# Rebalancing the Vector and Scalar engines in a fused cross-attention and MoE kernel: layer-norm scaling, PSUM evacuation, routing steps and the step timetable

A Trainium2 kernel in Tile, reviewed for correctness before it was run.

## The reference

~~~python
import numpy as np
import jax
import jax.numpy as jnp
def _softmax(x, axis=-1):
    return jax.nn.softmax(x, axis=axis)
def _gelu(x):
    return jax.nn.gelu(x, approximate=True)
def _silu(x):
    return jax.nn.silu(x)
def _sigmoid(x):
    return jax.nn.sigmoid(x)
def _layernorm(x, axis=-1, eps=1e-05):
    m = jnp.mean(x, axis=axis, keepdims=True)
    v = jnp.var(x, axis=axis, keepdims=True)
    return (x - m) / jnp.sqrt(v + eps)
def _scatter_add(tgt, idx, src, axis=0):
    return tgt.at[idx].add(src)
def _segment_sum(src, seg, n):
    return jax.ops.segment_sum(src, seg, n)
kernel_name = 'mk_xattn_ffn_d1_seqx_r8_feebc7'
def setup_inputs(seed: int=0):
    np.random.seed(seed)
    _w = jnp.asarray
    def _rec_inputs():
        import jax
        import jax.numpy as jnp
        _rk = jax.random.key(seed)
        x = 7.22e-05 + 1 * jax.random.normal(jax.random.fold_in(_rk, 1), (64, 128, 128), jnp.float32)
        _lenS = 128 - jax.random.randint(jax.random.fold_in(_rk, 7), (64,), 0, max(1, 128 // 4) + 1, jnp.int32)
        _lenS2 = 77 - jax.random.randint(jax.random.fold_in(_rk, 8), (64,), 0, max(1, 77 // 4) + 1, jnp.int32)
        _ctx_768P = jax.random.normal(jax.random.fold_in(_rk, 11), (64, 16, 96), jnp.float32)
        _ctx_768c = jax.random.dirichlet(jax.random.fold_in(_rk, 511), 0.3 * jnp.ones((16,), jnp.float32), (64, 77))
        _ctx_768t = jnp.einsum('bsk,bkd->bsd', _ctx_768c, _ctx_768P)
        _ctx_768t = _ctx_768t * jax.lax.rsqrt(jnp.mean(jnp.square(_ctx_768t)) + 1e-12) * 0.953939
        ctx_768 = -7.36909e-05 + 0.999899 * (_ctx_768t + 0.3 * jax.random.normal(jax.random.fold_in(_rk, 611), (64, 77, 96), jnp.float32))
        return (x, ctx_768)
    x, ctx_768 = _rec_inputs()
    def _L0_xattn_setup():
        import jax, jax.numpy as jnp
        import numpy as np
        NUM_HEADS = 16
        HEAD_DIM = 64
        INNER = NUM_HEADS * HEAD_DIM
        QUERY_DIM = 128
        CONTEXT_DIM = 96
        SCALE = HEAD_DIM ** (-0.5)
        key = jax.random.key(seed)
        ks = jax.random.split(key, 6)
        B, NQ, NKV = (8, 128, 256)
        query = jax.random.normal(ks[0], (B, NQ, QUERY_DIM), dtype=jnp.float32)
        context = jax.random.normal(ks[1], (B, NKV, CONTEXT_DIM), dtype=jnp.float32)
        w_q = jax.random.normal(ks[2], (QUERY_DIM, INNER), dtype=jnp.float32) * QUERY_DIM ** (-0.5)
        w_kv = jax.random.normal(ks[3], (CONTEXT_DIM, 2 * INNER), dtype=jnp.float32) * CONTEXT_DIM ** (-0.5)
        w_out = jax.random.normal(ks[4], (INNER, QUERY_DIM), dtype=jnp.float32) * INNER ** (-0.5)
        b_out = jax.random.normal(ks[5], (QUERY_DIM,), dtype=jnp.float32) * 0.01
        return {'query': query, 'context': context, 'w_q': w_q, 'w_kv': w_kv, 'w_out': w_out, 'b_out': b_out}
    _L0_xattn_all = _L0_xattn_setup()
    _L0_xattn_in = {k: v for k, v in _L0_xattn_all.items() if k in ('w_q', 'w_kv', 'w_out', 'b_out')}
    del _L0_xattn_all
    def _L0_ffn_setup():
        import jax, jax.numpy as jnp
        import numpy as np
        H = 128
        I = 176
        E = 8
        TOPK = 2
        ROUTING_SCALE = 1.0
        W_STD = 0.02
        key = jax.random.key(seed)
        ks = jax.random.split(key, 8)
        x = jax.random.normal(ks[0], (2, 128, H), dtype=jnp.float32)
        router_w = jax.random.normal(ks[1], (E, H), dtype=jnp.float32) * W_STD
        w1 = jax.random.normal(ks[2], (E, I, H), dtype=jnp.float32) * W_STD
        w2 = jax.random.normal(ks[3], (E, H, I), dtype=jnp.float32) * W_STD
        w3 = jax.random.normal(ks[4], (E, I, H), dtype=jnp.float32) * W_STD
        sw1 = jax.random.normal(ks[5], (I, H), dtype=jnp.float32) * W_STD
        sw2 = jax.random.normal(ks[6], (H, I), dtype=jnp.float32) * W_STD
        sw3 = jax.random.normal(ks[7], (I, H), dtype=jnp.float32) * W_STD
        return {'x': x, 'router_w': router_w, 'w1': w1, 'w2': w2, 'w3': w3, 'sw1': sw1, 'sw2': sw2, 'sw3': sw3}
    _L0_ffn_all = _L0_ffn_setup()
    _L0_ffn_in = {k: v for k, v in _L0_ffn_all.items() if k in ('router_w', 'w1', 'w2', 'w3', 'sw1', 'sw2', 'sw3')}
    del _L0_ffn_all
    return {'x': x, 'ctx_768': ctx_768, 'L0_xattn_w_q': _L0_xattn_in['w_q'], 'L0_xattn_w_kv': _L0_xattn_in['w_kv'], 'L0_xattn_w_out': _L0_xattn_in['w_out'], 'L0_xattn_b_out': _L0_xattn_in['b_out'], 'L0_ffn_router_w': _L0_ffn_in['router_w'], 'L0_ffn_w1': _L0_ffn_in['w1'], 'L0_ffn_w2': _L0_ffn_in['w2'], 'L0_ffn_w3': _L0_ffn_in['w3'], 'L0_ffn_sw1': _L0_ffn_in['sw1'], 'L0_ffn_sw2': _L0_ffn_in['sw2'], 'L0_ffn_sw3': _L0_ffn_in['sw3']}
def reference(x, ctx_768, L0_xattn_w_q, L0_xattn_w_kv, L0_xattn_w_out, L0_xattn_b_out, L0_ffn_router_w, L0_ffn_w1, L0_ffn_w2, L0_ffn_w3, L0_ffn_sw1, L0_ffn_sw2, L0_ffn_sw3):
    import jax
    import jax.numpy as jnp
    def _L0_xattn_ref(query, context, w_q, w_kv, w_out, b_out):
        import jax, jax.numpy as jnp
        import numpy as np
        NUM_HEADS = 16
        HEAD_DIM = 64
        INNER = NUM_HEADS * HEAD_DIM
        QUERY_DIM = 128
        CONTEXT_DIM = 96
        SCALE = HEAD_DIM ** (-0.5)
        B, NQ, _ = query.shape
        NKV = context.shape[1]
        q = query @ w_q
        kv = context @ w_kv
        k, v = jnp.split(kv, 2, axis=-1)
        q = q.reshape(B, NQ, NUM_HEADS, HEAD_DIM).transpose(0, 2, 1, 3)
        k = k.reshape(B, NKV, NUM_HEADS, HEAD_DIM).transpose(0, 2, 1, 3)
        v = v.reshape(B, NKV, NUM_HEADS, HEAD_DIM).transpose(0, 2, 1, 3)
        scores = jnp.einsum('bhqd,bhkd->bhqk', q, k) * SCALE
        attn = jax.nn.softmax(scores, axis=-1)
        out = jnp.einsum('bhqk,bhkd->bhqd', attn, v)
        out = out.transpose(0, 2, 1, 3).reshape(B, NQ, INNER)
        return out @ w_out + b_out
    def _L0_ffn_ref(x, router_w, w1, w2, w3, sw1, sw2, sw3):
        import jax, jax.numpy as jnp
        import numpy as np
        H = 128
        I = 176
        E = 8
        TOPK = 2
        ROUTING_SCALE = 1.0
        W_STD = 0.02
        B, S, _ = x.shape
        x2 = x.reshape(-1, H)
        T = x2.shape[0]
        logits = x2 @ router_w.T
        scores = jax.nn.softmax(logits, axis=-1)
        _, idx = jax.lax.top_k(scores, TOPK)
        rw = jax.lax.stop_gradient(jnp.take_along_axis(logits, idx, axis=-1))
        rw = rw * ROUTING_SCALE
        gate = jnp.zeros((T, E), dtype=x2.dtype)
        gate = gate.at[jnp.arange(T)[:, None], idx].add(rw)
        moe_out = jnp.zeros_like(x2)
        for e in range(E):
            h = jax.nn.silu(x2 @ w1[e].T) * (x2 @ w3[e].T)
            y = h @ w2[e].T
            moe_out = moe_out + gate[:, e:e + 1] * y
        sh = jax.nn.silu(x2 @ sw1.T) * (x2 @ sw3.T)
        moe_out = moe_out + sh @ sw2.T
        return moe_out.reshape(B, S, H)
    x = x + _L0_xattn_ref(_layernorm(x, axis=-1), ctx_768, L0_xattn_w_q, L0_xattn_w_kv, L0_xattn_w_out, L0_xattn_b_out)
    x = x + _L0_ffn_ref(_layernorm(x, axis=-1), L0_ffn_router_w, L0_ffn_w1, L0_ffn_w2, L0_ffn_w3, L0_ffn_sw1, L0_ffn_sw2, L0_ffn_sw3)
    return x
_drawn_inputs = setup_inputs
def setup_inputs(seed=0):
    import zlib
    import numpy as np
    out = dict(_drawn_inputs(seed))
    spreads = {}
    factors = {'L0_xattn_b_out': 5.546,
     'L0_ffn_router_w': 8.0,
     'L0_ffn_w1': 8.0,
     'L0_ffn_w2': 8.0,
     'L0_ffn_w3': 8.0,
     'L0_ffn_sw1': 8.0,
     'L0_ffn_sw2': 8.0,
     'L0_ffn_sw3': 8.0}
    for name, (base, spread) in spreads.items():
        noise = np.random.default_rng([zlib.crc32(name.encode()), seed]).standard_normal(out[name].shape)
        drawn = base * np.exp(spread * noise) if base else spread * noise
        out[name] = jnp.asarray(drawn.astype(out[name].dtype))
    for name, factor in factors.items():
        out[name] = (out[name] * factor).astype(out[name].dtype)
    return out
~~~

## The kernel before

This version passed the check below.

~~~python
from contextlib import ExitStack
import concourse.bass as bass
import concourse.tile as tile
from concourse import mybir
from concourse._compat import with_exitstack
from concourse.masks import make_identity
F32 = mybir.dt.float32
BF16 = mybir.dt.bfloat16
I32 = mybir.dt.int32
AF = mybir.ActivationFunctionType
ALU = mybir.AluOpType
AX = mybir.AxisListType
B, NQ, D = 64, 128, 128
NKV, DC = 77, 96
KP = 96
NH, HD = 16, 64
INNER = NH * HD
NT = NH * KP // 128
E, I = 8, 176
IR = I - 128
HI = 64 + IR
W1, W3, WR, W2F, W2R, WALL = 0, 128, 256, 256 + HI, 384 + HI, 512 + HI
G = 4
NG = B // G
SETS = (7, 5, 3)
QUAD = 4
def n_quads(n):
    return -(-(2 * n * G * NQ // 128 + E - 1) // QUAD)
T = G * NQ
TK = G * NKV
EPS = 1e-5
AHEAD = 2
NAT = 3
NHR = 3
NX1 = 3
DW = D + 2
NOWHERE = 1e6
LEAST = 2.0**-126
SCALE = HD ** -0.5
@with_exitstack
def xattn_moe_kernel(
    ctx: ExitStack,
    tc: tile.TileContext,
    x: bass.AP,
    ctxT: bass.AP,
    wqT: bass.AP,
    wkT: bass.AP,
    wvT: bass.AP,
    w_out: bass.AP,
    b_out: bass.AP,
    rwT: bass.AP,
    wx: bass.AP,
    wsh: bass.AP,
    out: bass.AP,
):
    nc = tc.nc
    PSUM = bass.MemoryType.PSUM
    const = ctx.enter_context(tc.tile_pool(name="const", bufs=1))
    grp = ctx.enter_context(tc.tile_pool(name="grp", bufs=2))
    dram = ctx.enter_context(tc.tile_pool(name="dram", bufs=1, space=bass.MemoryType.DRAM))
    small = ctx.enter_context(tc.tile_pool(name="small", bufs=3))
    ps_s = ctx.enter_context(tc.tile_pool(name="ps_s", bufs=1, space=PSUM))
    ps_g = ctx.enter_context(tc.tile_pool(name="ps_g", bufs=6, space=PSUM))
    fold = tc.alloc_tile_pool(name="fold", bufs=1)
    wqT_sb = fold.tile([HD, NH, D], F32, name="wqT_sb")
    wkT_sb = fold.tile([HD, NH, DC], F32, name="wkT_sb")
    wvT_sb = fold.tile([HD, NH, DC], F32, name="wvT_sb")
    wo_sb = fold.tile([HD, NH, D], F32, name="wo_sb")
    nc.sync.dma_start(out=wkT_sb, in_=wkT.rearrange("(h p) d -> p h d", p=HD))
    nc.scalar.dma_start(out=wqT_sb, in_=wqT.rearrange("(h p) d -> p h d", p=HD))
    def load_inputs(g):
        xg = grp.tile([128, G, D], F32, tag="xg", name=f"xg_{g}", bufs=2)
        nc.sync.dma_start(out=xg, in_=x[g * G : (g + 1) * G].rearrange("b t d -> t b d"))
        cT = grp.tile([DC, G, KP], F32, tag="cT", name=f"cT_{g}", bufs=3)
        nc.sync.dma_start(out=cT, in_=ctxT[:, g * G : (g + 1) * G, :])
        return xg, cT
    inputs = {0: load_inputs(0)}
    nc.scalar.dma_start(out=wvT_sb, in_=wvT.rearrange("(h p) d -> p h d", p=HD))
    nc.sync.dma_start(out=wo_sb, in_=w_out.rearrange("(h p) d -> p h d", p=HD))
    bo_sb = const.tile([128, D], F32, name="bo_sb")
    rw_sb = const.tile([D, E], F32, name="rw_sb")
    wsh_sb = const.tile([128, WALL], F32, name="wsh_sb")
    nc.scalar.dma_start(out=bo_sb, in_=b_out.rearrange("(o d) -> o d", o=1).broadcast_to([128, D]))
    nc.sync.dma_start(out=rw_sb, in_=rwT)
    nc.sync.dma_start(out=wsh_sb, in_=wsh)
    ident = const.tile([128, 128], F32, name="ident")
    make_identity(nc, ident)
    mhalf = const.tile([128, G], F32, name="mhalf")
    nc.gpsimd.memset(mhalf, -0.5)
    ats = []
    for i in range(NAT):
        a = const.tile([128, 8, KP], F32, name=f"at_{i}")
        nc.gpsimd.memset(a, 0.0)
        ats.append(a)
    most = max(SETS)
    rows = most * T + 128
    nb = QUAD * n_quads(most)
    rank = const.tile([128, G, E], F32, name="rank")
    upto = const.tile([128, E, E], F32, name="upto")
    first_row = const.tile([128, E], F32, name="first_row")
    block_no = const.tile([128, nb], F32, name="block_no")
    block_row = const.tile([128, nb], F32, name="block_row")
    ones = const.tile([128, 128], BF16, name="ones")
    before = const.tile([128, 128], BF16, name="before")
    dest = const.tile([128, most, 2 * G], F32, name="dest")
    spare = const.tile([128, nb], F32, name="spare")
    hrs = [const.tile([128, T], F32, name=f"hr_{i}") for i in range(NHR)]
    nobody = const.tile([128, DW], F32, name="nobody")
    def iota(to, pattern, base, step):
        nc.gpsimd.iota(to, pattern, base=base, channel_multiplier=step, allow_small_or_imprecise_dtypes=True)
    def more_constants():
        for e in range(E):
            nc.gpsimd.memset(rank[:, :, e : e + 1], float(E - e))
        nc.gpsimd.memset(upto, 0.0)
        for e in range(E):
            nc.gpsimd.memset(upto[:, e, : e + 1], 1.0)
            nc.gpsimd.memset(first_row[:, e : e + 1], float(e * rows))
        iota(block_no, [[1, nb]], 0, 0)
        iota(block_row, [[128, nb]], 0, 0)
        nc.gpsimd.memset(ones, 1.0)
        nc.gpsimd.affine_select(before, ones, [[1, 128]], ALU.is_gt, 0.0, base=0, channel_multiplier=-1)
        iota(dest, [[2 * T, most], [1, 2 * G]], 0, 2 * G)
        iota(spare, [[128, nb]], most * 2 * T, 1)
        for h in hrs:
            nc.gpsimd.memset(h, 0.0)
        nc.gpsimd.memset(nobody, 0.0)
        nc.gpsimd.memset(nobody[:, D : D + 1], NOWHERE)
        for to in sent:
            nc.sync.dma_start(out=to[E * rows :, :], in_=nobody)
    sent = [dram.tile([E * rows + 128, DW], F32, name=f"sent_{i}") for i in range(len(SETS))]
    answers = [dram.tile([most * 2 * T + nb * 128, D], F32, name=f"answers_{i}") for i in range(len(SETS))]
    parked = [dram.tile([128, G, D], F32, name=f"parked_{g}") for g in range(NG)]
    wkq_sb = const.tile([DC, NH, D], F32, name="wkq_sb")
    wvo_sb = const.tile([DC, NH, D], F32, name="wvo_sb")
    def bank(name, p=128):
        return ps_g.tile([128, 512], F32, tag="g", name=name)[:p]
    def fold_weights(dst, left, right, name):
        for q in range(NH // 4):
            pw = bank(f"{name}_{q}", DC)
            for k in range(4):
                h = 4 * q + k
                nc.tensor.matmul(pw[:, k * D : (k + 1) * D], left[:, h, :], right[:, h, :], start=True, stop=True)
            to = dst[:, 4 * q : 4 * q + 4, :].rearrange("p h d -> p (h d)")
            if q % 2 == 0:
                nc.scalar.copy(to, pw)
            else:
                nc.vector.tensor_copy(to, pw)
    fold_weights(wkq_sb, wkT_sb, wqT_sb, "pwq")
    fold_weights(wvo_sb, wvT_sb, wo_sb, "pwv")
    fold.release()
    bat = ctx.enter_context(tc.tile_pool(name="bat", bufs=2))
    ffn = ctx.enter_context(tc.tile_pool(name="ffn", bufs=2))
    per_set = ctx.enter_context(tc.tile_pool(name="per_set", bufs=2))
    class Norm:
        def __init__(self, name, src):
            self.name, self.src = name, src
        def stats(self):
            st = small.tile([128, G, 6], F32, tag="st", name=f"st_{self.name}")
            self.mv = small.tile([128, G, 2], F32, tag="mv", name=f"mv_{self.name}")
            for b in range(G):
                nc.vector.bn_stats(st[:, b, :], self.src[:, b, :])
            for b in range(G):
                nc.vector.bn_aggr(self.mv[:, b, :], st[:, b, :])
            ve = small.tile([128, G], F32, tag="ve", name=f"ve_{self.name}")
            nc.vector.tensor_scalar(ve, self.mv[:, :, 1], EPS, None, ALU.add)
            self.rs = small.tile([128, G], F32, tag="rs", name=f"rs_{self.name}")
            nc.gpsimd.tensor_tensor(self.rs, ve, mhalf, ALU.pow)
        def scale(self, to):
            self.to = to
            for b in range(G):
                nc.vector.tensor_scalar(
                    to[:, b, :], self.src[:, b, :], self.mv[:, b, 0:1], self.rs[:, b : b + 1], ALU.subtract, ALU.mult
                )
        def transposed(self, tag):
            pt = bank(f"pxT_{self.name}")
            for b in range(G):
                nc.tensor.transpose(pt[:, b * 128 : (b + 1) * 128], self.to[:, b, :], ident)
            xT = grp.tile([D, T], F32, tag=tag, name=f"{tag}_{self.name}")
            nc.scalar.copy(xT, pt)
            return xT
    def over_keys(a):
        return a.rearrange("p r (j o) -> p r j o", o=1).broadcast_to([128, 2, 4, NKV])
    class Attention:
        def __init__(self, g):
            self.g = g
            self.xg, self.cT = inputs.pop(g)
            self.norm = Norm(f"a{g}", self.xg)
            self.kx = grp.tile([D, NH, TK], F32, tag="kx", name=f"kx_{g}")
            self.vo, self.aT, self.at = {}, {}, {}
        def normed(self):
            xn = grp.tile([128, G, D], F32, tag="xn", name=f"xn_{self.g}", bufs=1)
            self.norm.scale(xn)
        def transpose(self):
            self.xnT = self.norm.transposed("xnT")
        def residual(self):
            self.x1 = grp.tile([128, G, D], F32, tag="x1", name=f"x1_{self.g}", bufs=NX1)
            nc.gpsimd.tensor_tensor(
                self.x1, self.xg, bo_sb.rearrange("p (o d) -> p o d", o=1).broadcast_to([128, G, D]), ALU.add
            )
        def keys(self, h):
            pk = bank(f"pk_{self.g}_{h}")
            nc.tensor.matmul(
                pk[:, :TK].rearrange("p (b k) -> p b k", k=NKV),
                wkq_sb[:, h, :],
                self.cT[:, :, :NKV],
                start=True,
                stop=True,
            )
            nc.scalar.copy(self.kx[:, h, :], pk[:, :TK])
        def scores(self, b, t):
            n = f"{self.g}_{b}_{t}"
            ts, ks = slice(b * NQ, (b + 1) * NQ), slice(b * NKV, (b + 1) * NKV)
            ps = ps_s.tile([128, 2, 512], F32, tag="s", name=f"ps_{n}")
            for r in range(2):
                h = 8 * t + 4 * r
                nc.tensor.matmul(
                    ps[:, r, : 4 * NKV].rearrange("p (j k) -> p j k", k=NKV),
                    self.xnT[:, ts],
                    self.kx[:, h : h + 4, ks],
                    start=True,
                    stop=True,
                )
            sc = ps[:, :, : 4 * NKV].rearrange("p r (j k) -> p r j k", k=NKV)
            mx = small.tile([128, 2, 4], F32, tag="mx", name=f"mx_{n}")
            nc.vector.tensor_reduce(mx, sc, AX.X, ALU.max)
            full = ats[(2 * (self.g * G + b) + t) % NAT]
            at = full.rearrange("p (r j) k -> p r j k", r=2)[:, :, :, :NKV]
            nc.vector.tensor_tensor(at, sc, over_keys(mx), ALU.subtract)
            self.at[b, t] = full
        def exps(self, b, t):
            at = self.at[b, t].rearrange("p (r j) k -> p r j k", r=2)[:, :, :, :NKV]
            nc.scalar.activation(at, at, AF.Exp, scale=SCALE)
        def weights(self, b, t):
            n = f"{self.g}_{b}_{t}"
            at = self.at[b, t].rearrange("p (r j) k -> p r j k", r=2)[:, :, :, :NKV]
            sm = small.tile([128, 2, 4], F32, tag="sm", name=f"sm_{n}")
            nc.vector.tensor_reduce(sm, at, AX.X, ALU.add)
            ri = small.tile([128, 2, 4], F32, tag="ri", name=f"ri_{n}")
            nc.vector.reciprocal(ri, sm)
            nc.gpsimd.tensor_tensor(at, at, over_keys(ri), ALU.mult)
        def values(self, b):
            self.vo[b] = vo = bat.tile([128, NT, D], F32, tag="vo", name=f"vo_{self.g}_{b}")
            for i in range(3):
                pv = bank(f"pv_{self.g}_{b}_{i}")
                for r in range(4):
                    h, k = divmod(4 * i + r, 3)
                    nc.tensor.matmul(
                        pv[r * 32 : (r + 1) * 32],
                        self.cT[:, b, 32 * k : 32 * (k + 1)],
                        wvo_sb[:, h::4, :],
                        start=True,
                        stop=True,
                    )
                dst = vo[:, i::3, :]
                src = pv.rearrange("p (m d) -> p m d", d=D)
                if i == 1:
                    nc.vector.tensor_copy(dst, src)
                else:
                    nc.scalar.copy(dst, src)
        def transposes(self, b, t):
            n = f"{self.g}_{b}_{t}"
            if t == 0:
                self.aT[b] = bat.tile([128, NT, NQ], F32, tag="aT", name=f"aT_{self.g}_{b}")
            aT = self.aT[b]
            keys = self.at.pop((b, t)).rearrange("p h k -> p (h k)")
            for i, m in enumerate((4, 2)):
                pa = bank(f"pa_{n}_{i}")
                for j in range(m):
                    c = 512 * i + 128 * j
                    nc.tensor.transpose(pa[:, j * NQ : (j + 1) * NQ], keys[:, c : c + 128], ident)
                dst = aT[:, 6 * t + 4 * i : 6 * t + 4 * i + m, :].rearrange("p m q -> p (m q)")
                nc.scalar.copy(dst, pa[:, : m * NQ])
        def out(self, b):
            vo, aT = self.vo.pop(b), self.aT.pop(b)
            py = bank(f"py_{self.g}_{b}")
            for m in range(NT):
                nc.tensor.matmul(py[:, :D], aT[:, m, :], vo[:, m, :], start=(m == 0), stop=(m == NT - 1))
            nc.vector.tensor_tensor(self.x1[:, b, :], py[:, :D], self.x1[:, b, :], ALU.add)
    def wide(a, shape):
        return a.rearrange("p (b o) -> p b o", o=1).broadcast_to(shape)
    def tops(a, shape):
        return a.rearrange("p (o e) -> p o e", o=1).broadcast_to(shape)
    class Set:
        def __init__(self, i, start):
            self.i, self.start, self.n = i, start, SETS[i]
            self.quads = n_quads(self.n)
            self.count = None
            self.scatters = []
            self.answered = []
    hr_no = [0]
    def gated(name, up):
        p1 = bank(f"p1_{name}")
        up(p1, W1, 128)
        p3 = bank(f"p3_{name}")
        up(p3, W3, 128)
        a = ffn.tile([128, T], F32, tag="a", name=f"a_{name}")
        nc.scalar.activation(a, p1, AF.Tanh, scale=0.5)
        u = ffn.tile([128, T], F32, tag="u", name=f"u_{name}")
        nc.vector.scalar_tensor_tensor(u, a, 1.0, p1, ALU.add, ALU.mult)
        h = ffn.tile([128, T], F32, tag="h", name=f"h_{name}", bufs=3)
        nc.vector.tensor_tensor(h, u, p3, ALU.mult)
        return h
    def gated_rest(name, up):
        pr = bank(f"ph_{name}")
        up(pr, WR, HI)
        a = ffn.tile([128, T], F32, tag="a", name=f"ar_{name}")
        nc.scalar.activation(a[:IR], pr[:IR], AF.Tanh, scale=0.5)
        u = ffn.tile([128, T], F32, tag="u", name=f"ur_{name}")
        nc.vector.scalar_tensor_tensor(u[64:HI], a[:IR], 1.0, pr[:IR], ALU.add, ALU.mult)
        hr = hrs[hr_no[0] % NHR]
        hr_no[0] += 1
        nc.vector.tensor_tensor(hr[:IR], u[64:HI], pr[64:HI], ALU.mult)
        return hr
    class Router:
        def __init__(self, g, st, x1):
            self.g, self.st, self.x1 = g, st, x1
            self.j = g - st.start if st else None
            self.norm = Norm(f"f{g}", x1)
        def t3(self, tag):
            return small.tile([128, G, E], F32, tag=tag, name=f"{tag}_{self.g}", bufs=1)
        def t2(self, tag):
            return small.tile([128, G], F32, tag=tag, name=f"{tag}_{self.g}", bufs=1)
        def stats(self):
            self.norm.stats()
        def normed(self):
            self.pay = grp.tile([128, 2, G, DW], F32, tag="pay", name=f"pay_{self.g}", bufs=1)
            self.norm.scale(self.pay[:, 0, :, :D])
        def transpose(self):
            self.x2T = self.norm.transposed("x2T")
            nc.scalar.copy(self.pay[:, 1, :, :D], self.pay[:, 0, :, :D])
        def logits(self):
            pl = bank(f"pl_{self.g}")
            for b in range(G):
                nc.tensor.matmul(
                    pl[:, b * E : (b + 1) * E], self.x2T[:, b * NQ : (b + 1) * NQ], rw_sb, start=True, stop=True
                )
            self.lg = lg = self.t3("lg")
            nc.vector.tensor_copy(lg.rearrange("p b e -> p (b e)"), pl[:, : G * E])
            m = self.t2("gm")
            nc.vector.tensor_reduce(m, lg, AX.X, ALU.max)
            self.sc = sc = self.t3("gsc")
            nc.vector.tensor_tensor(sc, lg, wide(m, sc.shape), ALU.subtract)
            nc.scalar.activation(sc, sc, AF.Exp)
        def first_max(self, src, k):
            mk = self.t2(f"gm{k}")
            nc.vector.tensor_reduce(mk, src, AX.X, ALU.max)
            eq = self.t3(f"geq{k}")
            nc.vector.tensor_tensor(eq, src, wide(mk, src.shape), ALU.is_equal)
            nc.vector.tensor_tensor(eq, eq, rank, ALU.mult)
            ik = self.t2(f"gi{k}")
            nc.vector.tensor_reduce(ik, eq, AX.X, ALU.max)
            nc.vector.tensor_tensor(self.oh[:, k], eq, wide(ik, src.shape), ALU.is_equal)
        def choose(self):
            sc = self.sc
            s = self.t2("gs")
            nc.vector.tensor_reduce(s, sc, AX.X, ALU.add)
            ri = self.t2("gri")
            nc.vector.reciprocal(ri, s)
            nc.vector.tensor_tensor(sc, sc, wide(ri, sc.shape), ALU.mult)
            nc.vector.scalar_tensor_tensor(sc, sc, LEAST, sc, ALU.is_ge, ALU.mult)
            self.oh = small.tile([128, 2, G, E], F32, tag="oh", name=f"oh_{self.g}", bufs=1)
            self.first_max(sc, 0)
            rest = self.t3("grest")
            nc.vector.scalar_tensor_tensor(rest, self.oh[:, 0], -2.0, sc, ALU.mult, ALU.add)
            self.first_max(rest, 1)
        def place(self):
            st, g, j, oh = self.st, self.g, self.j, self.oh
            sel = small.tile([128, G, E], BF16, tag="sel", name=f"sel_{g}", bufs=2)
            nc.vector.tensor_tensor(sel, oh[:, 0], oh[:, 1], ALU.add)
            pr = bank(f"pr_{g}")[:, : G * E]
            nc.tensor.matmul(pr, before, sel.rearrange("p b e -> p (b e)"), start=True, stop=False)
            if j:
                nc.tensor.matmul(
                    pr.rearrange("p (b e) -> p b e", e=E), ones, tops(st.count, [128, G, E]), start=False, stop=False
                )
            for k in range(1, G):
                nc.tensor.matmul(
                    pr[:, k * E :],
                    ones,
                    sel[:, : G - k, :].rearrange("p b e -> p (b e)"),
                    start=False,
                    stop=(k == G - 1),
                )
            at = self.t3("place")
            nc.vector.tensor_tensor(
                at, pr.rearrange("p (b e) -> p b e", e=E), tops(first_row, [128, G, E]), ALU.add
            )
            pos = small.tile([128, 2 * G], F32, tag="pos", name=f"pos_{g}", bufs=1)
            for src, to, by in ((at, pos, 1.0), (self.lg, self.pay[:, :, :, D + 1].rearrange("p c b -> p c b"), 0.5)):
                m = small.tile([128, 2, G, E], F32, tag="picked", name=f"picked_{g}", bufs=2)
                for k in range(2):
                    nc.vector.scalar_tensor_tensor(m[:, k], oh[:, k], by, src, ALU.mult, ALU.mult)
                if to is pos:
                    nc.vector.tensor_reduce(pos, m.rearrange("p c b e -> p (c b) e"), AX.X, ALU.add)
                else:
                    nc.vector.tensor_reduce(to, m, AX.X, ALU.add)
            self.row = small.tile([128, 2 * G], I32, tag="row", name=f"row_{g}", bufs=2)
            nc.vector.tensor_copy(self.row, pos)
            nc.vector.tensor_copy(
                self.pay[:, :, :, D], dest[:, j, :].rearrange("p (c b) -> p c b", c=2)
            )
            count = small.tile([128, E], BF16, tag="count", name=f"count_{g}", bufs=2)
            part = small.tile([128, E], F32, tag="part", name=f"part_{g}", bufs=1)
            nc.vector.tensor_reduce(part, sel.rearrange("p b e -> p e b"), AX.X, ALU.add)
            if j:
                nc.vector.tensor_tensor(count, part, st.count, ALU.add)
            else:
                nc.vector.tensor_copy(count, part)
            st.count = count
        def send(self, c, b):
            st = self.st
            i = c * G + b
            ins = nc.gpsimd.indirect_dma_start(
                out=sent[st.i],
                out_offset=bass.IndirectOffsetOnAxis(ap=self.row[:, i : i + 1], axis=0),
                in_=self.pay[:, c, b, :],
                in_offset=None,
            )
            for other in st.scatters:
                tc.declare_no_dep(ins.ins, other.ins, reason="rows of their own")
            st.scatters.append(ins)
        def up(self, to, c, m):
            nc.tensor.matmul(to[:m], wsh_sb[:, c : c + m], self.x2T, start=True, stop=True)
        def shared_up(self):
            self.h = gated(f"s{self.g}", self.up)
        def shared_rest(self):
            self.hr = gated_rest(f"s{self.g}", self.up)
        def shared_down(self):
            py = bank(f"pf_{self.g}")
            for b in range(G):
                ts = slice(b * NQ, (b + 1) * NQ)
                nc.tensor.matmul(py[:, ts], self.h[:, ts], wsh_sb[:, W2F:W2R], start=True, stop=False)
                nc.tensor.matmul(py[:, ts], self.hr[:, ts], wsh_sb[:, W2R:], start=False, stop=True)
            x1f = self.x1.rearrange("p b d -> p (b d)")
            nc.vector.scalar_tensor_tensor(x1f, py, 0.5, x1f, ALU.mult, ALU.add)
        def park(self):
            nc.sync.dma_start(out=parked[self.g], in_=self.x1)
    class Dense(Router):
        def __init__(self, g, st, x1):
            super().__init__(g, st, x1)
            self.w, self.he, self.hre = {}, {}, {}
        def gates(self):
            sel = self.t3("place")
            nc.vector.tensor_tensor(sel, self.oh[:, 0], self.oh[:, 1], ALU.add)
            self.gate = self.t3("gate")
            nc.vector.scalar_tensor_tensor(self.gate, self.lg, 0.5, sel, ALU.mult, ALU.mult)
        def load(self, e):
            self.w[e] = ffn.tile([128, WALL], F32, tag="w", name=f"w_d{e}", bufs=3 * QUAD)
            nc.sync.dma_start(out=self.w[e], in_=wx[e * 128 : (e + 1) * 128, :])
        def up_of(self, e):
            def up(to, c, m):
                nc.tensor.matmul(to[:m], self.w[e][:, c : c + m], self.x2T, start=True, stop=True)
            return up
        def first(self, e):
            self.he[e] = gated(f"d{e}", self.up_of(e))
        def rest(self, e):
            self.hre[e] = gated_rest(f"d{e}", self.up_of(e))
        def down(self, e):
            py = bank(f"pd_{e}")
            for b in range(G):
                ts = slice(b * NQ, (b + 1) * NQ)
                nc.tensor.matmul(py[:, ts], self.he[e][:, ts], self.w[e][:, W2F:W2R], start=True, stop=False)
                nc.tensor.matmul(py[:, ts], self.hre[e][:, ts], self.w[e][:, W2R:], start=False, stop=True)
            for b in range(G):
                nc.vector.scalar_tensor_tensor(
                    self.x1[:, b, :],
                    py[:, b * NQ : (b + 1) * NQ],
                    self.gate[:, b, e : e + 1],
                    self.x1[:, b, :],
                    ALU.mult,
                    ALU.add,
                )
                if e == E - 1:
                    nc.sync.dma_start(out=out[self.g * G + b], in_=self.x1[:, b, :])
    def values(a, most):
        return nc.values_load_multi_w_load_instructions(
            a,
            engines=[mybir.EngineType.SP],
            min_val=0,
            max_val=most,
            skip_runtime_bounds_check_because="counts and tables lie in this range whatever the inputs",
        )[1]
    def tables(st):
        n = st.i
        nq = QUAD * st.quads
        pc = bank(f"pc_{n}")[:, :E]
        nc.tensor.matmul(pc, ones, st.count, start=True, stop=True)
        def t(tag, *shape):
            return small.tile([128, *shape], F32, tag=tag, name=f"{tag}_{n}", bufs=1)
        cnt = t("cnt", E)
        nc.vector.tensor_copy(cnt, pc)
        end = small.tile([128, E], I32, tag="end", name=f"end_{n}", bufs=1)
        nc.vector.tensor_tensor(end, cnt, first_row, ALU.add)
        ends = values(end[0:1, : E // 2], E * rows - 128) + values(end[0:1, E // 2 :], E * rows - 128)
        for r0 in ends:
            ins = nc.sync.dma_start(out=sent[n][bass.ds(r0, 128), :], in_=nobody)
            for other in st.scatters:
                tc.declare_no_dep(ins.ins, other.ins, reason="rows of their own")
            st.scatters.append(ins)
        nj = st.n * G
        c1 = t("c1", E, nj)
        nc.vector.tensor_tensor(c1, wide(cnt, c1.shape), tops(block_row[:, :nj], c1.shape), ALU.is_gt)
        blocks = t("blocks", E)
        nc.vector.tensor_reduce(blocks, c1, AX.X, ALU.add)
        c2 = t("c2", E, E)
        nc.vector.tensor_tensor(c2, upto, tops(blocks, c2.shape), ALU.mult)
        last = t("last", E)
        nc.vector.tensor_reduce(last, c2, AX.X, ALU.add)
        c3 = t("c3", nq, E)
        nc.vector.tensor_tensor(c3, wide(block_no[:, :nq], c3.shape), tops(last, c3.shape), ALU.is_ge)
        ex = t("ex", nq)
        nc.vector.tensor_reduce(ex, c3, AX.X, ALU.add)
        nc.vector.tensor_tensor(c3, c3, tops(blocks, c3.shape), ALU.mult)
        done = t("done", nq)
        nc.vector.tensor_reduce(done, c3, AX.X, ALU.add)
        r = t("r", nq)
        nc.vector.scalar_tensor_tensor(r, done, -128.0, block_row[:, :nq], ALU.mult, ALU.add)
        nc.vector.scalar_tensor_tensor(r, ex, float(rows), r, ALU.mult, ALU.add)
        st.from_row = per_set.tile([128, nq], I32, tag="from_row", name=f"from_row_{n}")
        nc.vector.tensor_scalar(st.from_row, r, float(E * rows), None, ALU.min)
        st.w_row = per_set.tile([128, nq], I32, tag="w_row", name=f"w_row_{n}")
        nc.vector.tensor_scalar(st.w_row, ex, float(E - 1), 128.0, ALU.min, ALU.mult)
    class Quad:
        def __init__(self, st, q):
            self.st, self.q, self.name = st, q, f"{st.i}_{q}"
        def load(self):
            st = self.st
            self.w = []
            self.xb = ffn.tile([128, QUAD, DW], F32, tag="xb", name=f"xb_{self.name}", bufs=4)
            first = slice(QUAD * self.q, QUAD * (self.q + 1))
            froms = values(st.from_row[0:1, first], E * rows)
            wrows = values(st.w_row[0:1, first], (E - 1) * 128)
            for j in range(QUAD):
                w = ffn.tile([128, WALL], F32, tag="w", name=f"w_{self.name}_{j}", bufs=3 * QUAD)
                ins = nc.sync.dma_start(out=self.xb[:, j, :], in_=sent[st.i][bass.ds(froms[j], 128), :])
                for other in st.scatters:
                    tc.add_manual_dep(
                        ins.ins,
                        other.ins.name,
                        mybir.DependencyInfo(mybir.DependencyClass.Sync, mybir.DependencyReason.DATA),
                        reason="rows of this block",
                    )
                nc.sync.dma_start(out=w, in_=wx[bass.ds(wrows[j], 128), :])
                self.w.append(w)
        def transpose(self):
            pt = bank(f"pt_{self.name}")
            for j in range(QUAD):
                nc.tensor.transpose(pt[:, j * 128 : (j + 1) * 128], self.xb[:, j, :D], ident)
            self.xT = ffn.tile([D, T], F32, tag="xT", name=f"xT_{self.name}")
            nc.scalar.copy(self.xT, pt)
            self.to = small.tile([128, QUAD], I32, tag="to", name=f"to_{self.name}")
            nc.vector.tensor_tensor(
                self.to, self.xb[:, :, D], spare[:, QUAD * self.q : QUAD * (self.q + 1)], ALU.min
            )
        def up(self, to, c, m):
            for j in range(QUAD):
                ts = slice(j * 128, (j + 1) * 128)
                nc.tensor.matmul(to[:m, ts], self.w[j][:, c : c + m], self.xT[:, ts], start=True, stop=True)
        def first(self):
            self.h = gated(self.name, self.up)
        def rest(self):
            self.hr = gated_rest(self.name, self.up)
        def down(self):
            py = bank(f"pq_{self.name}")
            for j in range(QUAD):
                ts = slice(j * 128, (j + 1) * 128)
                nc.tensor.matmul(py[:, ts], self.h[:, ts], self.w[j][:, W2F:W2R], start=True, stop=False)
                nc.tensor.matmul(py[:, ts], self.hr[:, ts], self.w[j][:, W2R:], start=False, stop=True)
            self.y = ffn.tile([128, QUAD, D], F32, tag="y", name=f"y_{self.name}")
            for j in range(QUAD):
                nc.scalar.mul(self.y[:, j, :], py[:, j * 128 : (j + 1) * 128], self.xb[:, j, D + 1 : D + 2])
        def answer(self, j):
            st = self.st
            ins = nc.gpsimd.indirect_dma_start(
                out=answers[st.i],
                out_offset=bass.IndirectOffsetOnAxis(ap=self.to[:, j : j + 1], axis=0),
                in_=self.y[:, j, :],
                in_offset=None,
            )
            for other in st.answered:
                tc.declare_no_dep(ins.ins, other.ins, reason="rows of their own")
            st.answered.append(ins)
    class Combine:
        def __init__(self, st, j):
            self.st, self.j = st, j
        def load(self):
            st, j = self.st, self.j
            self.ya = ffn.tile([128, 3, G, D], F32, tag="ya", name=f"ya_{st.i}_{j}")
            nc.sync.dma_start(out=self.ya[:, 0], in_=parked[st.start + j])
            nc.sync.dma_start(
                out=self.ya[:, 1:].rearrange("p c b d -> p (c b) d"),
                in_=answers[st.i][j * 2 * T : (j + 1) * 2 * T, :].rearrange("(p k) d -> p k d", p=128),
            )
        def add(self):
            for c in range(1, 3):
                nc.vector.tensor_tensor(self.ya[:, 0], self.ya[:, 0], self.ya[:, c], ALU.add)
        def store(self):
            g = self.st.start + self.j
            nc.sync.dma_start(out=out[g * G : (g + 1) * G].rearrange("b t d -> t b d"), in_=self.ya[:, 0])
    units = [(g, b, t) for g in range(NG) for b in range(G) for t in range(2)]
    plan = {}
    def at(when, *steps):
        plan.setdefault(when, []).extend(steps)
    atts = {}
    routers = {}
    sets = []
    def attention_of(g):
        if g not in atts:
            atts[g] = Attention(g)
        return atts[g]
    def prepare(g, k):
        a = attention_of(g)
        if k < 8:
            a.keys(2 * k)
            a.keys(2 * k + 1)
        elif k == 8:
            a.norm.stats()
            a.residual()
        elif k == 9:
            a.normed()
        elif k == 10:
            a.transpose()
    def load_group(g):
        inputs[g] = load_inputs(g)
    for g in range(NG):
        p = 16 * g
        if g + 1 < NG:
            if g + 2 < NG:
                at(p + 3, lambda g=g: load_group(g + 2))
            for k, when in enumerate((0, 1, 3, 4, 5, 7, 8, 9)):
                at(p + when, lambda g=g, k=k: prepare(g + 1, k))
            at(p + 2, lambda g=g: prepare(g + 1, 8))
            at(p + 4, lambda g=g: prepare(g + 1, 9))
            at(p + 6, lambda g=g: prepare(g + 1, 10))
    def route(g, step, *args):
        if g not in routers:
            st = next((s for s in sets if s.start <= g < s.start + s.n), None)
            routers[g] = (Router if st else Dense)(g, st, atts[g].x1)
        getattr(routers[g], step)(*args)
    def routing(g, p, *steps):
        for k, step in steps:
            at(p + k, lambda step=step: route(g, step))
    g = 0
    for i, n in enumerate(SETS):
        sets.append(Set(i, g))
        g += n
    assert g == NG - 1
    for g in range(NG):
        p = 16 * (g + 1)
        routing(g, p, (0, "stats"), (1, "normed"), (2, "transpose"), (3, "logits"), (4, "choose"))
    for st in sets:
        for g in range(st.start, st.start + st.n):
            p = 16 * (g + 1)
            routing(g, p, (6, "place"), (7, "shared_up"), (8, "shared_rest"), (10, "shared_down"), (12, "park"))
            for k in range(4):
                for c in range(2):
                    at(p + 7 + k, lambda g=g, c=c, b=k: routers[g].send(c, b))
        at(p + 7, lambda st=st: tables(st))
        st.ready = p + 14
    end = 16 * NG
    routing(NG - 1, end, (3, "shared_up"), (4, "shared_rest"), (5, "gates"), (5, "shared_down"))
    for e in range(E):
        p = end + 4 + 2 * e
        at(p - 3, lambda e=e: route(NG - 1, "load", e))
        at(p, lambda e=e: route(NG - 1, "first", e))
        at(p + 1, lambda e=e: route(NG - 1, "rest", e))
        at(p + 2, lambda e=e: route(NG - 1, "down", e))
    for st, after in zip(sets, sets[1:] + [None]):
        until = after.ready - 4 if after else end + 10
        for q in range(st.quads):
            quad = Quad(st, q)
            p = st.ready + (until - st.ready) * q // (st.quads - 1)
            at(p - 3, quad.load)
            at(p, quad.transpose)
            at(p + 1, quad.first)
            at(p + 2, quad.rest)
            at(p + 3, quad.down)
            for j in range(QUAD):
                at(p + 4 + j // 2, lambda quad=quad, j=j: quad.answer(j))
        for j in range(st.n):
            c = Combine(st, j)
            at(p + 7 + 2 * j, c.load)
            at(p + 10 + 2 * j, c.add)
            at(p + 11 + 2 * j, c.store)
    def run(when):
        for step in plan.pop(when, ()):
            step()
    def unit(k):
        g, b, t = units[k]
        return attention_of(g), b, t
    for k in (0, 1, 2, 3, 8, 4, 5, 9, 6, 7, 10):
        prepare(0, k)
    if NG > 1:
        load_group(1)
    for k in range(AHEAD):
        a, b, t = unit(k)
        a.scores(b, t)
        a.exps(b, t)
        a.weights(b, t)
        if k == 0:
            more_constants()
    for k in range(len(units) + 1):
        ahead = unit(k + AHEAD) if k + AHEAD < len(units) else None
        if ahead:
            ahead[0].scores(*ahead[1:])
        if k and k % 2 == 0:
            a, b, t = unit(k - 1)
            a.out(b)
        if k == len(units):
            break
        run(2 * k)
        a, b, t = unit(k)
        a.transposes(b, t)
        if ahead:
            ahead[0].exps(*ahead[1:])
        if t == 1:
            a.values(b)
        run(2 * k + 1)
        if ahead:
            ahead[0].weights(*ahead[1:])
    while plan:
        run(min(plan))
    last = {}
    for ins in list(nc.cur_bb.bb.instructions):
        before_it = last.get(ins.engine)
        if before_it is not None:
            tc.add_manual_dep(
                ins,
                before_it.name,
                mybir.DependencyInfo(mybir.DependencyClass.NoSync, mybir.DependencyReason.DATA),
                reason="program order",
            )
        last[ins.engine] = ins
def _laid_out(inputs):
    import numpy as np
    a = {k: np.asarray(v) for k, v in inputs.items()}
    f = np.float32
    def packed(w1, w3, w2):
        w = np.zeros((128, WALL), f)
        w[:, W1:W3] = w1[:128].T
        w[:, W3:WR] = w3[:128].T
        w[:, WR : WR + IR] = w1[128:].T
        w[:, WR + 64 : W2F] = w3[128:].T
        w[:, W2F:W2R] = w2[:, :128].T
        w[:IR, W2R:] = w2[:, 128:].T
        return w
    w1, w2, w3 = (a[f"L0_ffn_w{n}"] for n in (1, 2, 3))
    return {
        "x": a["x"],
        "ctxT": np.pad(a["ctx_768"].transpose(2, 0, 1), ((0, 0), (0, 0), (0, KP - NKV))),
        "wqT": a["L0_xattn_w_q"].T,
        "wkT": a["L0_xattn_w_kv"][:, :INNER].T,
        "wvT": a["L0_xattn_w_kv"][:, INNER:].T,
        "w_out": a["L0_xattn_w_out"],
        "b_out": a["L0_xattn_b_out"],
        "rwT": a["L0_ffn_router_w"].T,
        "wx": np.concatenate([packed(w1[e], w3[e], w2[e]) for e in range(E)]),
        "wsh": packed(a["L0_ffn_sw1"], a["L0_ffn_sw3"], a["L0_ffn_sw2"]),
    }
def kernel(**inputs):
    import numpy as _np
    import concourse.bacc as _bacc
    import concourse.tile as _tile
    from concourse.bass_utils import run_bass_kernel_spmd as _run
    nc = _bacc.Bacc("TRN2", target_bir_lowering=False, num_devices=1)
    arrays, args = {}, []
    for name, v in _laid_out(inputs).items():
        v = _np.ascontiguousarray(v)
        arrays[f"in_{name}_dram"] = v
        args.append(nc.dram_tensor(f"in_{name}_dram", v.shape, mybir.dt.from_np(v.dtype), kind="ExternalInput").ap())
    out = nc.dram_tensor("out_0_dram", (B, NQ, D), F32, kind="ExternalOutput").ap()
    with _tile.TileContext(nc) as tc:
        xattn_moe_kernel(tc, *args, out)
    r = _run(nc, [arrays], core_ids=[0])
    return r.results[0]["out_0_dram"]
~~~

## The change

The change takes load off the Vector engine. The layer-norm scale becomes a Scalar-engine Identity activation with a per-partition scale and bias, and all copies of the value products out of PSUM go to the Scalar engine. The top-2 choice is split into two steps, and the timetable of attention preparation, routing, shared expert, expert quads, answers and combines is spread out so that each engine's in-order stream meets its operands later and stalls less.

~~~diff
--- before.py
+++ after.py
@@ -166,11 +166,17 @@
             self.rs = small.tile([128, G], F32, tag="rs", name=f"rs_{self.name}")
             nc.gpsimd.tensor_tensor(self.rs, ve, mhalf, ALU.pow)
         def scale(self, to):
             self.to = to
+            shift = small.tile([128, G], F32, tag="shift", name=f"shift_{self.name}")
+            nc.vector.scalar_tensor_tensor(shift, self.mv[:, :, 0], -1.0, self.rs, ALU.mult, ALU.mult)
             for b in range(G):
-                nc.vector.tensor_scalar(
-                    to[:, b, :], self.src[:, b, :], self.mv[:, b, 0:1], self.rs[:, b : b + 1], ALU.subtract, ALU.mult
+                nc.scalar.activation(
+                    to[:, b, :],
+                    self.src[:, b, :],
+                    AF.Identity,
+                    scale=self.rs[:, b : b + 1],
+                    bias=shift[:, b : b + 1],
                 )
         def transposed(self, tag):
             pt = bank(f"pxT_{self.name}")
             for b in range(G):
@@ -252,12 +258,9 @@
                         stop=True,
                     )
                 dst = vo[:, i::3, :]
                 src = pv.rearrange("p (m d) -> p m d", d=D)
-                if i == 1:
-                    nc.vector.tensor_copy(dst, src)
-                else:
-                    nc.scalar.copy(dst, src)
+                nc.scalar.copy(dst, src)
         def transposes(self, b, t):
             n = f"{self.g}_{b}_{t}"
             if t == 0:
                 self.aT[b] = bat.tile([128, NT, NQ], F32, tag="aT", name=f"aT_{self.g}_{b}")
@@ -359,10 +362,11 @@
             nc.vector.tensor_tensor(sc, sc, wide(ri, sc.shape), ALU.mult)
             nc.vector.scalar_tensor_tensor(sc, sc, LEAST, sc, ALU.is_ge, ALU.mult)
             self.oh = small.tile([128, 2, G, E], F32, tag="oh", name=f"oh_{self.g}", bufs=1)
             self.first_max(sc, 0)
+        def choose_second(self):
             rest = self.t3("grest")
-            nc.vector.scalar_tensor_tensor(rest, self.oh[:, 0], -2.0, sc, ALU.mult, ALU.add)
+            nc.vector.scalar_tensor_tensor(rest, self.oh[:, 0], -2.0, self.sc, ALU.mult, ALU.add)
             self.first_max(rest, 1)
         def place(self):
             st, g, j, oh = self.st, self.g, self.j, self.oh
             sel = small.tile([128, G, E], BF16, tag="sel", name=f"sel_{g}", bufs=2)
@@ -626,13 +630,13 @@
         p = 16 * g
         if g + 1 < NG:
             if g + 2 < NG:
                 at(p + 3, lambda g=g: load_group(g + 2))
-            for k, when in enumerate((0, 1, 3, 4, 5, 7, 8, 9)):
+            for k, when in enumerate((0, 1, 2, 3, 4, 5, 7, 8)):
                 at(p + when, lambda g=g, k=k: prepare(g + 1, k))
-            at(p + 2, lambda g=g: prepare(g + 1, 8))
-            at(p + 4, lambda g=g: prepare(g + 1, 9))
-            at(p + 6, lambda g=g: prepare(g + 1, 10))
+            at(p + 8, lambda g=g: prepare(g + 1, 8))
+            at(p + 9, lambda g=g: prepare(g + 1, 9))
+            at(p + 10, lambda g=g: prepare(g + 1, 10))
     def route(g, step, *args):
         if g not in routers:
             st = next((s for s in sets if s.start <= g < s.start + s.n), None)
             routers[g] = (Router if st else Dense)(g, st, atts[g].x1)
@@ -646,22 +650,22 @@
         g += n
     assert g == NG - 1
     for g in range(NG):
         p = 16 * (g + 1)
-        routing(g, p, (0, "stats"), (1, "normed"), (2, "transpose"), (3, "logits"), (4, "choose"))
+        routing(g, p, (0, "stats"), (1, "normed"), (2, "transpose"), (3, "logits"), (4, "choose"), (5, "choose_second"))
     for st in sets:
         for g in range(st.start, st.start + st.n):
             p = 16 * (g + 1)
-            routing(g, p, (6, "place"), (7, "shared_up"), (8, "shared_rest"), (10, "shared_down"), (12, "park"))
+            routing(g, p, (7, "place"), (11, "shared_up"), (12, "shared_rest"), (14, "shared_down"), (17, "park"))
             for k in range(4):
                 for c in range(2):
-                    at(p + 7 + k, lambda g=g, c=c, b=k: routers[g].send(c, b))
-        at(p + 7, lambda st=st: tables(st))
-        st.ready = p + 14
+                    at(p + 8 + k, lambda g=g, c=c, b=k: routers[g].send(c, b))
+        at(p + 9, lambda st=st: tables(st))
+        st.ready = p + 15
     end = 16 * NG
-    routing(NG - 1, end, (3, "shared_up"), (4, "shared_rest"), (5, "gates"), (5, "shared_down"))
+    routing(NG - 1, end, (3, "shared_up"), (4, "shared_rest"), (6, "gates"), (6, "shared_down"))
     for e in range(E):
-        p = end + 4 + 2 * e
+        p = end + 5 + 2 * e
         at(p - 3, lambda e=e: route(NG - 1, "load", e))
         at(p, lambda e=e: route(NG - 1, "first", e))
         at(p + 1, lambda e=e: route(NG - 1, "rest", e))
         at(p + 2, lambda e=e: route(NG - 1, "down", e))
@@ -673,16 +677,16 @@
             at(p - 3, quad.load)
             at(p, quad.transpose)
             at(p + 1, quad.first)
             at(p + 2, quad.rest)
-            at(p + 3, quad.down)
+            at(p + (4 if after else 3), quad.down)
             for j in range(QUAD):
-                at(p + 4 + j // 2, lambda quad=quad, j=j: quad.answer(j))
+                at(p + 5 + j // 2, lambda quad=quad, j=j: quad.answer(j))
         for j in range(st.n):
             c = Combine(st, j)
-            at(p + 7 + 2 * j, c.load)
-            at(p + 10 + 2 * j, c.add)
-            at(p + 11 + 2 * j, c.store)
+            at(p + 8 + 2 * j, c.load)
+            at(p + 11 + 2 * j, c.add)
+            at(p + 12 + 2 * j, c.store)
     def run(when):
         for step in plan.pop(when, ()):
             step()
     def unit(k):
~~~

## The check

The check is the build for the chip, then a run in the instruction-level simulator with its race detector on. The run must end, and the outputs must be finite and agree with the reference within bounds. The ways it can end:

A. it passes
B. a data race: two accesses to the same memory (SBUF, PSUM or DRAM) that nothing orders, a PSUM bank conflict among them
C. a semaphore race: a wait that different increments can meet, or an increment or clear that is not ordered with a wait and can change what the wait sees
D. deadlock or hang: instructions wait on each other for ever, whether the build finds the cycle, the simulator stops, or the run times out
E. NaN or inf turns up in an output or on the way
F. wrong values: finite, but they differ from the reference by more than the check allows
G. a read of memory that was never written or still holds another tile's data, or an access out of bounds
H. the build refuses the kernel: no space, an operand or instruction that the hardware rules do not allow, or a check of the builder such as low-precision accumulation
I. the chip stops the program with an error

## The review, before the run

**Norm.** `shift` is (mean · -1) · rs, and Identity gives rs·x + shift, which equals (x − mean)·rs up to fp32 rounding. The Trainium skill's page "ScalarE: Activation LUTs" allows [128,1] pointer operands for both scale and bias. `nc.scalar.mul` in `down` already uses a pointer scale. The slices of `pay[:, 0, :, :D]` have matching shapes. A top-2 flip from this rounding is very unlikely.

**Space.** With 32-byte padding, the bytes per partition are:
- const 37,792, grp 68,672, small 7,264
- bat 24,576, ffn 73,088, per_set 1,024

That totals 212,416. `shift` adds 3·32, giving 212,512, against about 208 KiB. It is tight but fits.

**Group timetable** (p = 16g).
- `x1_{g+1}` is first written at p+8, and `x1_{g-2}` is parked at p+1. Three slots suffice.
- `xn` (one slot) lives from p+9 to p+10. `xnT` is ready at p+10, before the first `scores` of the next group at k = 8g+6.
- `pay` (one slot) lives from +1 to the last send at +11. The next one starts at +17.
- `oh`, `lg` and `gsc` die by +7. `choose_second` uses `self.sc`, which is still live.
- `tables` at +9 follows `place` at +7. `count` has two slots.

**Sends against quad loads.** The last sends are at 123, 203 and 251. The first quad loads are at 124, 204 and 252. So `st.scatters` is complete when `load` adds its Sync dependencies. Sends that come after `tables` still write rows disjoint from the `nobody` rows.

**Tail.** Set 2 quads sit at 255, 256, 258, 259, 261, 262, 264, 266. This region deserves the least trust, because each engine is pinned to program order and slots run short.

- `h` (3 slots): s15 (259), q2 (259) and q3 (260) are all live when d0 is written at 261. q2's `down` follows in slot 261 and `shared_down` is at 262. DVE therefore waits on PE work that is later in the program. PE reaches q2's `down` needing only `h`/`hr` from 259–260, w already loaded, and a bank freed by the s15 rest step at 260. Nothing there needs DVE past the blocked write. Waiting for s15's own slot also closes: the banks for ph(q3), pt(q4) and pf come from reads at 260 or earlier. This is a stall, not a cycle.
- `to` (3 slots): q3 writes at 259, while q0's answers moved to 260–261. Likewise q4 waits on answers through 262, q5 through 264, q6 through 265 and q7 through 267. Each answer needs only `y` (ACT at 258, 259, 261, 262, 264) and an older `to`. The Pool stream there holds only answers, so none waits on the blocked DVE write.
- `w` (12 slots): q3's load at 256 waits for q0's `down` at 258. The earlier version had the same kind of wait (256 against 257). Following the SP stream, d0 waits for `down` q1, q4 for q1/q2, q5 for q2/q3, d1 for q3, q6 for q3/d0/q4, d2 for q4, and q7 for q4/q5. In each case PE runs that `down` before it needs the new tile.
- `hrs` (3, rotated by hand): d0's rest at 262 overwrites s15's buffer. `shared_down` is appended earlier in the same slot, so the read comes first. Later reuses also follow their reads.
- `y` (2): q2's `down` at 261 comes after q0's last answers in that slot, and later pairs follow suit. `xb` (4) and `xT` (2) also hold.
- `ya` (2): the store of j precedes the load of j+2 in the same slot. Combine loads at 211, 259 and 274 follow the last answers at 209, 257 and 272.
- Dense: `choose_second` 261, `gates` 262, first `down` 263.

**PSUM.** Each bank is consumed in the step that fills it. Moving a reader from DVE to ACT only changes the tracked engine.

**Uninitialised reads.** `hrs` and `ats` are still zeroed, and the padding rows of `sent` are still filled by `nobody`. No new read precedes its write.

Chances: A 85%, B 2%, C 1%, D 6%, E 0.5%, F 2%, G 0.5%, H 2.5%, I 0.5%.
Forecast: A

## The result

The version passed the check.

## An earlier try

An earlier version of this change deadlocked:

~~~text
DeadlockException: Deadlock detected!
Tile w_2_5_3_11850 (needed by I-11852, InstDMACopy from kernel.py::547) is waiting for a slot of tag 'w' of pool 'ffn' (bufs=12); all of that tag's slots are held by w_2_3_0_11646, w_2_3_1_11649, w_2_3_2_11652, w_2_3_3_11655, w_2_4_0_11746, w_2_4_1_11749, w_2_4_2_11752, w_2_4_3_11755, w_2_5_0_11841, w_2_5_1_11844, w_2_5_2_11847, w_d0_11706.
If the tiles on a line above must be live at the same time, raise bufs= for their tag or give some of them another tag.
  line 776, in kernel: with _tile.TileContext(nc) as tc:
~~~

From that version to this one:

~~~diff
--- before.py
+++ after.py
@@ -668,7 +668,7 @@
         at(p - 3, lambda e=e: route(NG - 1, "load", e))
         at(p, lambda e=e: route(NG - 1, "first", e))
         at(p + 1, lambda e=e: route(NG - 1, "rest", e))
-        at(p + 3, lambda e=e: route(NG - 1, "down", e))
+        at(p + 2, lambda e=e: route(NG - 1, "down", e))
     for st, after in zip(sets, sets[1:] + [None]):
         until = after.ready - 4 if after else end + 10
         for q in range(st.quads):
@@ -678,7 +678,7 @@
             at(p, quad.transpose)
             at(p + 1, quad.first)
             at(p + 2, quad.rest)
-            at(p + 4, quad.down)
+            at(p + (4 if after else 3), quad.down)
             for j in range(QUAD):
                 at(p + 5 + j // 2, lambda quad=quad, j=j: quad.answer(j))
         for j in range(st.n):
~~~

## Which parts matter

Each of these was run through the same check:

- the change without its part at lines 170 to 172 (from `for b in range(G):`) of the kernel before: passed the check
- the change without its part at lines 256 to 259 (from `if i == 1:`) of the kernel before: passed the check

## Why

**The tag `w` in the tail is the place that decides, and the earlier try shows the slip.** The tag has `bufs=3 * QUAD`, which is 12 slots, shared in the tail by the quads of the last set and the dense experts. Each engine is pinned to trace order by the closing loop with `reason="program order"`. A load that waits for a slot therefore holds back every later load on SP.

Tiles are first written in the order q0 to q3 (16 tiles), d0, q4, q5, d1, q6, d2, q7. The last tile of q5 is the 25th and needs 13 releases; d1 is the 26th and needs 14. The `down` steps of q0, q1 and q2 give 12.

**Earlier try.** The waiter in the message is `w_2_5_3_11850`. The listed holders are all of q3, d0, all of q4 and three tiles of q5, which matches the count. In code order:

- Slot 259 loads q5 and slot 260 loads d1, both on SP.
- Slot 263 runs d1's `first` and then q3's `down`, because the dense loop registers its steps before the quad loop.
- Slot 264 runs d0's `down`.

PE reaches d1's `first` and needs `w_d1`. That load sits on SP behind q5's last tile. That tile waits for a release by q3's `down` or d0's `down`, and both stand after d1's `first` on PE. The message shows only the waiting tile and the holders; the rest of the cycle is derived from the code.

**This version.** `at(p + (4 if after else 3), quad.down)` puts q3's `down` in slot 262, before d1's `first` in 263. It frees four slots, which serve q5's last tile, d1 and two tiles of q6.

The other line moves d0's `down` to slot 263. Later needs close the same way:

- q6's last tile needs 18 releases: q3, then d0 at 263, then q4 at 264.
- d2 needs a nineteenth, from q4, before its `first` at 265.
- q7's last tile needs 23: q4, d1 and q5, the last two at 265, before its `first` at 267.

**Two moves, not separated.** By the count, moving only the dense `down` would still leave d1 one release short, because q3's `down` would stay behind d1's `first` in 263. By the same count, moving only the quad `down` would break this cycle. Neither was run alone.

**Shared tag `h` (3 slots).** d0's write in 261 waits for a release by `down` of q2, later in the same slot. PE reaches that `down` with operands made in slots 259 and 260, so DVE stalls but no cycle forms.

**Sends and quad loads.** `for other in st.scatters:` in `load` sees only sends already traced. The last sends stand in 123, 203 and 251, and the first loads in 124, 204 and 252. A load traced before a send would lack that explicit dependency; this was not run.

**Norm and evacuation.** `shift` holds −mean·rs, so the activation gives rs·x − mean·rs. The change passed without its part at lines 170 to 172, and also without its part at lines 256 to 259. Neither engine move is needed for the pass, and neither breaks it.

**Not settled.** The numeric margin is not shown, nor how near any top-2 choice is to flipping. The pass shows that SBUF holds the tiles, but does not confirm the review's byte total.

## On a chip

The skill page "ScalarE: Activation LUTs" gives the scale and bias as one fused multiply-add with a single rounding and Identity a generation-time budget of 1 ULP, so the new norm should stay close on a chip. Nothing shown compares it with the simulator bit for bit, and a near tie in the routing could in principle fall the other way.

## The review in hindsight

The forecast was right, and the place it trusted least, the tail, is where the earlier try deadlocked. The deciding step was following the `w` tag along the SP stream and concluding "In each case PE runs that `down` before it needs the new tile." Applied to d1 ("d1 for q3"), that test separates the two versions: q3's `down` is in slot 262 here, while in the earlier try it is in 263 behind d1's `first`.

One detail is short. "q7 for q4/q5" leaves out d1, whose `down` in 265 gives the 22nd release before q5's gives the 23rd. The conclusion stands.

The review gave the slots for `h` and `to` but not the tile-by-tile release counts for `w`, so a reader has to work out that the margin at d1 is one slot of the timetable.

## What to carry to other kernels

When a change delays the step that frees a shared tag, number the tiles of that tag in first-write order and find which release each one needs. Then check that the releasing step stands, on its own engine, before anything that needs this tile or any tile loaded behind it in the same queue. Include the order inside one timetable slot: in the earlier try, a later dense step registered ahead of a quad's `down` in the same slot closed the cycle.
